# A change to a kernel

A Trainium2 kernel in raw Bass. Each change is traced through the code before it is run; then its result is given, and at the end why.

## The inputs

The reference program's inputs, by name, type and shape:

~~~text
x: float32 [2, 1024, 2048]
ctx_4096: float32 [2, 2048, 2048]
L0_xattn_x1_scale: float32 [1]
L0_xattn_x1_zp: float32 [1]
L0_xattn_x2_scale: float32 [1]
L0_xattn_x2_zp: float32 [1]
L0_ffn_codebooks: float32 [32, 128, 64]
L0_ffn_bias: float32 [2048]
L0_ffn_ln_weight: float32 [32]
L0_ffn_codes: int32 [32, 2048]
L0_ffn_centroids: int32 [32, 32]
~~~

## The kernel

This version passes the check below. Parts that the changes do not touch are left out, as marked.

~~~python
from contextlib import ExitStack
import numpy as np
import concourse.bass as bass
from concourse import mybir
ALU = mybir.AluOpType
ACT = mybir.ActivationFunctionType
AX = mybir.AxisListType
F32 = mybir.dt.float32
F16 = mybir.dt.float16
U8 = mybir.dt.uint8
I32 = mybir.dt.int32
P = 128
NB = 512
EPS = 1e-5
X_SCALE = 256.0
W_TOP = 2.0 ** 14
TINY = 2.0 ** -100
def wait(engine, semaphore, value):
    if not (isinstance(value, int) and value <= 0):
        engine.wait_ge(semaphore, value)
class Tile:
    def __init__(self, t, half=None, odd=None):
        self.t = t
        self.half = t // 2 if half is None else half
        self.odd = t % 2 if odd is None else odd
def xattn_ffn(nc, x, ctx, s1, z1, s2, z2, codebooks, bias, lnw, codes, centroids, out):
    B, S, D = x.shape
    K, N = ctx.shape[1], ctx.shape[2]
    C, J, SUB = codebooks.shape
    O = codes.shape[1]
    NCL = centroids.shape[1]
    T = B * S // P
    TB = T // B
    KP = K // (2 * P)
    KT = D // P
    OB = O // NB
    G = KT // 4
# ... lines 38 to 41 left out
    x1_dram = nc.dram_tensor("x1_spill", [T, P, D], F32).ap()
    xT_dram = nc.dram_tensor("x2T_spill", [T + 1, P, D], F32).ap()
    codes_dram = nc.dram_tensor("codes_u8", [OB, C, NB], U8).ap()
    cent_dram = nc.dram_tensor("centroids_u8", [C, NCL], U8).ap()
    with ExitStack() as es:
        def sb(name, shape, dt):
            return es.enter_context(nc.sbuf_tensor(name, shape, dt))
        def sem(name):
            return es.enter_context(nc.semaphore(name))
        r_big = sb("r_big", [P, 3 * KT * 2 * NB], F16)
        r_x = sb("r_x", [P, 2 * D], F32)
        r_x1 = sb("r_x1", [P, D], F32)
# ... lines 54 to 56 left out
        r_q1T = sb("r_q1T", [P, 2 * K], F16)
        w0 = sb("w0", [P, KT, 2, NB], F16)
        q1 = sb("q1", [P, K], U8)
        cbh = sb("cbh", [P, C, SUB], F16)
        cbl = sb("cbl", [P, C, SUB], F16)
        id16 = sb("id16", [P, P], F16)
        id32 = sb("id32", [P, P], F32)
        cw = sb("cw", [P, KT, 2 * NCL], F16)
# ... lines 65 to 71 left out
        sv = sb("sv", [P, 32], F32)
        q2 = r_big[:, 0:KP * 2 * N].rearrange("p (k e n) -> p k e n", k=KP, e=2)
        c8 = r_big[:, KP * 2 * N:].bitcast(U8).rearrange("p (k e n) -> p k e n", k=KP, e=2)
        codes0 = r_big[:, KP * 2 * N:KP * 2 * N + C * NB // 2].bitcast(U8)
        hot0 = [r_big[:, KP * 2 * N + C * NB // 2 + h * 2 * NB:][:, 0:2 * NB] for h in range(8)]
        xt = [r_x[:, 0:D], r_x[:, D:2 * D]]
        x1 = r_x1[:, :]
        x2 = r_x2[:, :]
        xT = r_xT[:, :].rearrange("p (v k t) -> p v k t", v=2, k=KT)
        stage = [region.rearrange("p (e n) -> p e n", e=2)
                 for region in (r_ctx[:, 0:N], r_ctx[:, N:2 * N], r_xT[:, :].bitcast(F32), r_x1[:, :])]
        q1T = [r_q1T[:, h * K:(h + 1) * K] for h in range(2)]
        cb32 = r_x1[:, :].rearrange("p (c s) -> p c s", c=C)
        codes32 = r_xT[0:C, :].bitcast(I32)
        cent32 = r_ctx[0:C, 0:NCL].bitcast(I32)
        codes8 = r_q1T[0:C, K:K + O // 2].bitcast(U8)
        cent8 = stats2[0:C, :, :].rearrange("p a b -> p (a b)").bitcast(U8)[:, 0:NCL]
        cent8_b = scores[:, :, :].rearrange("p a b -> p (a b)").bitcast(U8)[:, 0:C * NCL]
        cent_hot = r_q1T[:, K + O // 2:K + O // 2 + C * NCL]
        w123 = r_big[:, :].rearrange("p (w n) -> p w n", n=2 * NB)
        xo = [r_x[:, h * 3 * NB:(h + 1) * 3 * NB] for h in range(2)]
        y_u = r_x[:, 6 * NB:7 * NB]
        y_v = r_x[:, 7 * NB:8 * NB]
        bias_b = r_x1[:, :]
        xTin = [r_ctx[:, h * D:(h + 1) * D].bitcast(F16).rearrange("p (v k t) -> p v k t", v=2, k=KT)
                for h in range(2)]
        hot = [r_q1T[:, h * 2 * NB:(h + 1) * 2 * NB] for h in range(2)]
        code_g = [region.bitcast(U8) for region in (r_q1T[:, K:2 * K], r_xT[:, 0:D])]
        sm = [r_x2[:, h * T * NCL:(h + 1) * T * NCL].rearrange("p (t k) -> p t k", t=T) for h in range(3)]
        sm_col = [r_x2[:, 3 * T * NCL + h * T:3 * T * NCL + (h + 1) * T] for h in range(4)]
        def col(i, n=1):
            return sv[:, i:i + n]
# ... lines 104 to 106 left out
        eps_c, mhalf, lane = col(13), col(14), col(15)
        wmax, wscale, winv = col(16), col(17), col(18)
# ... lines 109 to 111 left out
        t1, fence = col(30), col(31)
        act_fence = sb("act_fence", [P, 4], F32)
        credits = sb("credits", [P, 4], F32)
        wpow = sb("wpow", [P, 2], F32)
        half_c = sb("half_c", [P, T], F32)
        ps = es.enter_context(nc.psum_tensor("ps", [P, 8, NB], F32))
        q_ps = ps[:, 4, :].bitcast(F16).rearrange("p (k t) -> p k t", k=KP)
        x_ps = [ps[:, 5, :], ps[:, 6, :]]
        s_ps = ps[:, 7, :]
        cw_ps = ps[:, 0:2, :].rearrange("p a b -> p (a b)").rearrange("p (k n) -> p k n", k=KT)
        w_ps = [ps[:, 4:6, :], ps[:, 6:8, :]]
        w0_ps = [ps[:, 0:2, :], ps[:, 3:5, :]]
        consts_loaded = sem("consts_loaded")
        cb_loaded = sem("cb_loaded")
        codes_loaded = sem("codes_loaded")
        cent_loaded = sem("cent_loaded")
        codes8_ready = sem("codes8_ready")
        cent8_ready = sem("cent8_ready")
        codes_stored = sem("codes_stored")
        cent_stored = sem("cent_stored")
        codes0_loaded = sem("codes0_loaded")
        cent_b_loaded = sem("cent_b_loaded")
        pool_consts = sem("pool_consts")
# ... lines 135 to 138 left out
        w_abs = sem("w_absmax")
        w_all = sem("w_absmax_all")
        w_scaled = sem("w_scale_steps")
        cbh_ready = sem("cbh_ready")
        cbl_ready = sem("cbl_ready")
        cent_hot_ready = sem("cent_hot_ready")
        cw_done = sem("cw_done")
        cw_ready = sem("cw_ready")
# ... lines 147 to 157 left out
        mv1_ready = sem("mv1_ready")
        ln1_var, ln1_rstd, ln1_scale, ln1_prod, ln1_ready = [
            sem(f"ln1_{n}") for n in ("var", "rstd", "scale", "prod", "ready")]
# ... lines 161 to 172 left out
        lo_ready = sem("lo_ready")
# ... lines 174 to 198 left out
        def stage_of(b, k, h):
            if b == 0:
                return k % 2 * 2 + h, k // 2 + 1
            return h, k + (KP // 2 + 1)
        def q2_by_dve(b, k, h):
            return h == 0 if b else k == KP - 1
        HALVES = [(b, k, h) for b in range(B) for k in range(KP) for h in range(2)]
        def q2_wait(engine, b, k, h):
            dve = q2_by_dve(b, k, h)
            upto = HALVES[:HALVES.index((b, k, h)) + 1]
            engine.wait_ge(q2_dve if dve else q2_act, sum(q2_by_dve(*i) == dve for i in upto))
        def q2_free(engine, k):
            if k < KP - 2:
                engine.wait_ge(q2_used, k + 1)
            else:
                engine.wait_ge(main_done, 4 * TB)
        W0_DVE = (3, 4, 6, 10, 12)
        def w0_wait(engine, c):
            dve = c in W0_DVE
            engine.wait_ge(w0_dve if dve else w0_act, sum((i in W0_DVE) == dve for i in range(c + 1)))
        def walk(engine, tile, first, last):
            pairs = (last - first + 1) // 2
            with engine.Fori(0, pairs) as i:
                tile(Tile(i * 2 + first, i + first // 2, first % 2))
                tile(Tile(i * 2 + (first + 1), i + (first + 1) // 2, (first + 1) % 2))
        @block.sync
        def _(sp):
            def load_x(t, h):
                cols = slice(h * D // 2, (h + 1) * D // 2)
                sp.dma_start(xt[t.odd][:, cols], x_v[t.t][:, cols]).then_inc(x_loaded[t.odd][h], 16)
            def load_ctx(b, k, h):
                if b == 0:
                    wait(sp, c8_ready, (k - 2) * 2 + h + 1 if k >= 2 else 0)
                else:
                    first = isinstance(k, int) and k == 0
                    sp.wait_ge(c8_ready, (KP - 2) * 2 + h + 1 if first else (KP + k - 1) * 2 + h + 1)
                i = stage_of(b, k, h)[0]
                sp.dma_start(stage[i], ctx_v[b][k, h]).then_inc(ctx_loaded[i], 16)
            load_x(Tile(0), 0)
            load_x(Tile(0), 1)
            for c, src in ((s1_c, s1), (s2_c, s2), (z1_c, z1), (z2_c, z2), (lnw_b[:, :], lnw)):
                sp.dma_start(c, src.partition_broadcast(P)).then_inc(consts_loaded, 16)
            sp.dma_start(codes32, codes).then_inc(codes_loaded, 16)
            sp.dma_start(cent32, centroids).then_inc(cent_loaded, 16)
            sp.dma_start(cb32, codebooks.rearrange("c j s -> j c s")).then_inc(cb_loaded, 16)
            sp.wait_ge(codes8_ready, 1)
            sp.dma_start(codes_dram.rearrange("b c n -> c b n"),
                         codes8.rearrange("c (b n) -> c b n", b=OB)).then_inc(codes_stored, 16)
            sp.wait_ge(cent8_ready, 1)
            sp.dma_start(cent_dram, cent8).then_inc(cent_stored, 16)
            load_ctx(0, 0, 0)
            load_ctx(0, 0, 1)
            sp.wait_ge(cent_stored, 16)
            sp.dma_start(cent8_b, cent_dram.rearrange("c k -> (c k)").partition_broadcast(P)).then_inc(cent_b_loaded, 16)
            for k in range(1, KP):
                load_ctx(0, k, 0)
                if k == 1:
                    sp.wait_ge(cbl_ready, 1)
                load_ctx(0, k, 1)
                if k == 2:
                    load_x(Tile(1), 0)
                    load_x(Tile(1), 1)
            def halves(t, more_x, at_once):
                for h in range(2):
                    sp.wait_ge(x1_written, t.t * 4 + (2 * h + 2))
                    if more_x:
                        load_x(Tile(t.t + 2, t.half + 1, t.odd), h)
                    store_x1(t, h)
                    if h == int(at_once) and not (isinstance(t.t, int) and t.t == 0):
                        store_xT(t, -1)
            def tile(t, more_ctx=False, more_x=True, at_once=False):
                if more_ctx:
                    load_ctx(1, t.t, 0)
                    load_ctx(1, t.t, 1)
                halves(t, more_x, at_once)
            def store_x1(t, h):
                cols = slice(h * D // 2, (h + 1) * D // 2)
                sp.dma_start(x1_dram[t.t][:, cols], x1[:, cols]).then_inc(x1_stored, 16)
            def load_xT(t):
                sp.dma_start(r_ctx[:, t.odd * D:(t.odd + 1) * D], xT_dram[t.t + 1]).then_inc(xT_loaded[t.odd], 16)
            def load_codes(g):
                odd = g.odd
                wait(sp, hot_ready, (g.t - 1) * 4)
                sp.dma_start(code_g[odd], codes_dram.rearrange("b (g c) n -> (b g) (c n)", c=8)[g.t + 4]
                             .partition_broadcast(P)).then_inc(group_loaded[odd], 16)
            def store_xT(t, d):
                sp.wait_ge(lo_ready, (t.t + d) * 4 + 4)
                sp.dma_start(xT_dram[t.t + (d + 1)], r_xT[:, :].bitcast(F32)).then_inc(xT_stored, 16)
            tile(Tile(0), more_ctx=True, at_once=True)
# ... lines 288 to 297 left out
            q2_wait(sp, 1, KP - 1, 1)
            sp.wait_ge(codes_stored, 16)
            sp.dma_start(codes0, codes_dram[0].rearrange("c n -> (c n)").partition_broadcast(P)).then_inc(codes0_loaded, 16)
            tile(Tile(14), more_x=False)
# ... lines 302 to 311 left out
            def load_x1(t, stored, blocks):
                wait(sp, out_stored[t.odd], stored)
                sp.dma_start(xo[t.odd][:, 0:len(blocks) * NB],
                             x1_dram[t.t][:, blocks[0] * NB:(blocks[-1] + 1) * NB]).then_inc(xo_loaded[t.odd], 16)
            def step2(t, products, stored, blocks, group=None):
                if group is not None:
                    load_codes(group)
                sp.wait_ge(y_done, products)
                load_xT(t)
                load_x1(t, stored, blocks)
            def store(t, n_out, blocks):
                for n, ob in enumerate(blocks):
                    sp.wait_ge(out_ready, n_out + n + 1)
                    sp.dma_start(out_v[t.t][:, ob * NB:(ob + 1) * NB], xo[t.odd][:, n * NB:(n + 1) * NB]).then_inc(out_stored[t.odd], 16)
# ... lines 326 to 357 left out
        def _(pool):
            nc.gpsimd.memset(id32[:, :], 0.0).then_inc(ids_cleared, 1)
            nc.gpsimd.memset(eps_c, EPS)
            nc.gpsimd.memset(mhalf, -0.5)
# ... lines 362 to 364 left out
            nc.gpsimd.iota(lane, [[0, 1]], base=0, channel_multiplier=1,
                           allow_small_or_imprecise_dtypes=True).then_inc(pool_consts, 1)
            pool.wait_ge(ids_cleared, 1)
            nc.gpsimd.affine_select(out=id32[:, :], in_=id32[:, :], compare_op=ALU.not_equal, fill=1.0, base=0,
                                    pattern=[[-1, P]], channel_multiplier=1).then_inc(id32_ready, 1)
            pool.wait_ge(pool_consts, 1)
            def ln1(t):
                pool.wait_ge(mv1_ready, t.t + 1)
                nc.gpsimd.tensor_tensor(v1, mv1[:, 1:2], eps_c, ALU.add).then_inc(ln1_var, 1)
                pool.wait_ge(ln1_var, t.t + 1)
                nc.gpsimd.tensor_tensor(r1, v1, mhalf, ALU.pow).then_inc(ln1_rstd, 1)
                pool.wait_ge(ln1_rstd, t.t + 1)
                wait(pool, q1_ready, t.t)
                nc.gpsimd.tensor_tensor(ab1[:, 0:2], r1.to_broadcast([P, 2]), rs_pm, ALU.mult).then_inc(ln1_scale, 1)
                pool.wait_ge(ln1_scale, t.t + 1)
                nc.gpsimd.tensor_tensor(t1, mv1[:, 0:1], ab1[:, 1:2], ALU.mult).then_inc(ln1_prod, 1)
                pool.wait_ge(ln1_prod, t.t + 1)
                nc.gpsimd.tensor_tensor(ab1[:, 2:3], t1, z1_c, ALU.add).then_inc(ln1_ready, 1)
            def ln2(t):
                pool.wait_ge(mv2_ready, t.t + 1)
                nc.gpsimd.tensor_tensor(v2, mv2[:, 1:2], eps_c, ALU.add).then_inc(ln2_var, 1)
                pool.wait_ge(ln2_var, t.t + 1)
                nc.gpsimd.tensor_tensor(r2, v2, mhalf, ALU.pow).then_inc(ln2_rstd, 1)
                pool.wait_ge(ln2_rstd, t.t + 1)
                wait(pool, x2_ready, t.t)
                nc.gpsimd.tensor_tensor(ab2[:, 0:2], r2.to_broadcast([P, 2]), xs_pm, ALU.mult).then_inc(ln2_scale, 1)
                pool.wait_ge(ln2_scale, t.t + 1)
                nc.gpsimd.tensor_tensor(ab2[:, 2:3], mv2[:, 0:1], ab2[:, 1:2], ALU.mult).then_inc(ln2_ready, 1)
            pool.wait_ge(scalars, 4)
            ln1(Tile(0))
            pool.wait_ge(w_abs, 1)
            nc.gpsimd.partition_all_reduce(wmax, wpow[:, 0:1], P, bass.bass_isa.ReduceOp.max).then_inc(w_all, 1)
            def tile(t):
                ln1(Tile(t.t + 1))
                ln2(t)
            ln1(Tile(1))
            ln2(Tile(0))
            walk(pool, tile, 1, 6)
            tile(Tile(7))
            tile(Tile(8))
            walk(pool, tile, 9, 14)
            ln2(Tile(15))
            pool.wait_ge(soft_var, 1)
            nc.gpsimd.tensor_tensor(sm_col[2], sm_col[1], half_c[:, :], ALU.pow).then_inc(soft_rstd, 1)
            pool.wait_ge(masks_part, 1)
            nc.gpsimd.partition_all_reduce(cmask[:, :], lnw_b[:, :], P, bass.bass_isa.ReduceOp.max).then_inc(masks_ready, 1)
        @block.scalar
        def _(act):
            def quantise(t):
                act.wait_ge(x_loaded[t.odd][0], t.half * 16 + 16)
                act.wait_ge(x_loaded[t.odd][1], t.half * 16 + 16)
                act.wait_ge(ln1_ready, t.t + 1)
                wait(act, q1_turned, t.t)
                nc.scalar.activation(q1[:, :], xt[t.odd], ACT.Identity, bias=ab1[:, 2:3],
                                     scale=ab1[:, 0:1]).then_inc(q1_ready, 1)
            def drain_q1T(t):
                act.wait_ge(q1_turned, t.t + 1)
                wait(act, main_done, t.t * 4 - 4)
                nc.scalar.activation(q1T[t.odd], ps[:, 4, :].bitcast(U8), ACT.Identity, bias=nz1).then_inc(q1T_ready, 1)
            def normalise(t):
                act.wait_ge(ln2_ready, t.t + 1)
                nc.scalar.activation(x2, x1, ACT.Identity, bias=ab2[:, 2:3], scale=ab2[:, 0:1]).then_inc(x2_ready, 1)
            def drain_hi(t, g):
                act.wait_ge(x2_turned, t.t * 4 + (g + 1))
                if g == 0:
                    wait(act, xT_stored, t.t * 16)
                nc.scalar.activation(xT[:, 0, 4 * g:4 * g + 4, :], x_ps[g % 2].rearrange("p (k t) -> p k t", k=4),
                                     ACT.Copy).then_inc(hi_ready, 1)
            def widen(b, k, h):
                act.wait_ge(c8_ready, (b * KP + k) * 2 + h + 1)
                if b == 1:
                    q2_free(act, k)
                cols = slice(h * N // 2, (h + 1) * N // 2)
                nc.scalar.activation(q2[:, k, :, cols], c8[:, k, :, cols], ACT.Identity, bias=nz2).then_inc(q2_act, 1)
            act.wait_ge(id32_ready, 1)
            nc.scalar.activation(id16[:, :], id32[:, :], ACT.Copy).then_inc(id16_ready, 1)
            act.wait_ge(scalars, 4)
            quantise(Tile(0))
            act.wait_ge(cbl_ready, 1)
            drain_q1T(Tile(0))
            act.wait_ge(cw_done, 1)
            nc.scalar.activation(cw[:, :, :], cw_ps, ACT.Copy).then_inc(cw_ready, 1)
            for k in range(KP):
                for h in range(2):
                    if not q2_by_dve(0, k, h):
                        widen(0, k, h)
                if k == 4:
                    quantise(Tile(1))
            act.wait_ge(codes_stored, 16)
            act.wait_ge(cw_done, 1)
            drain_q1T(Tile(1))
            def tile(t, last=False):
                before = Tile(t.t - 1, None if isinstance(t.t, int) else 0, 1 - t.odd)
                normalise(before)
                drain_hi(before, 0)
                drain_hi(before, 1)
                if not last:
                    quantise(Tile(t.t + 1, t.half + t.odd, 1 - t.odd))
                drain_hi(before, 2)
                drain_hi(before, 3)
                if not last:
                    drain_q1T(Tile(t.t + 1, t.half + t.odd, 1 - t.odd))
            tile(Tile(1))
            walk(act, tile, 2, 5)
            tile(Tile(6))
            mine = [(k, h) for k in range(KP) for h in range(2) if not q2_by_dve(1, k, h)]
            normalise(Tile(6))
            widen(1, *mine[0])
            drain_hi(Tile(6), 0)
            drain_hi(Tile(6), 1)
            widen(1, *mine[1])
            quantise(Tile(8))
            widen(1, *mine[2])
# ... lines 478 to 493 left out
            tile(Tile(15), last=True)
            def drain_w0(first, last):
                for c in range(first, last + 1):
                    if c not in W0_DVE:
                        act.wait_ge(w0_built, c + 1)
                        nc.scalar.activation(w0[:, c, :, :], w0_ps[c % 2], ACT.Copy).then_inc(w0_act, 1)
            drain_w0(0, 2)
            normalise(Tile(15))
# ... lines 502 to 507 left out
            drain_w0(12, 15)
            act.wait_ge(soft_shifted, 1)
            nc.scalar.activation(sm[0], sm[1], ACT.Exp).then_inc(soft_exp, 1)
            act.wait_ge(main_done, 4 * T)
            with act.Fori(0, 3) as i:
                for w in range(KT):
                    act.wait_ge(w_built, i * 16 + (w + 1))
                    nc.scalar.copy(act_fence[:, w % 4:w % 4 + 1], eps_c)
                    nc.scalar.activation(w123[:, bass.ds(i * 16 + w, 1), :].rearrange("p a n -> p (a n)"),
                                         w_ps[w % 2].rearrange("p a n -> p (a n)"),
                                         ACT.Copy).then_inc(w_drained, 1)
        @block.tensor
        def _(pe):
            def turn_q1(t):
                pe.wait_ge(q1_ready, t.t + 1)
                wait(pe, q1T_ready, t.t)
                pairs = q1[:, :].bitcast(F16)
                for k in range(KP):
                    mm = pe.transpose(q_ps[:, k, :], pairs[:, k * P:(k + 1) * P], id16[:, :])
                mm.then_inc(q1_turned, 1)
            def turn_x2(t, g):
                if g == 0:
                    pe.wait_ge(x2_ready, t.t + 1)
                if g >= 2:
                    pe.wait_ge(lo_ready, t.t * 4 + (g - 1))
                for k in range(4):
                    mm = pe.transpose(x_ps[g % 2][:, k * P:(k + 1) * P],
                                      x2[:, (4 * g + k) * P:(4 * g + k + 1) * P], id32[:, :])
                mm.then_inc(x2_turned, 1)
            def score(t):
                pe.wait_ge(lo_ready, t.t * 4 + 4)
                for k in range(KT):
                    pe.matmul(s_ps[:, 0:2 * NCL], xT[:, 0, k, :], cw[:, k, :], start=(k == 0), stop=False)
                for k in range(KT):
                    mm = pe.matmul(s_ps[:, 0:NCL], xT[:, 1, k, :], cw[:, k, 0:NCL], start=False, stop=(k == KT - 1))
                mm.then_inc(score_done, 1)
            def product(t, k, e, n):
                lhs = q1T[t.odd].rearrange("p (k t e) -> p k t e", k=KP, e=2)
                return pe.matmul(ps[:, n, :], lhs[:, k, :, e], q2[:, k, e, n * NB:(n + 1) * NB],
                                 start=(k == 0 and e == 0), stop=(k == KP - 1 and e == 1))
            USUAL = ((1, 7), (2, 7), (3, 4), (3, 7))
            LATE = ((2, 3), (3, 2), (3, 5), (4, 0))
            def tile(t, last=False, steps=USUAL):
                before = Tile(t.t - 1, 0, 1 - t.odd)
                pe.wait_ge(q1T_ready, t.t + 1)
                for n in range(4):
                    wait(pe, x1_written, t.t * 4 + (n - 3))
                    for k in range(KP):
                        if (n, k) == steps[0]:
                            turn_x2(before, 0)
                            turn_x2(before, 1)
                        if (n, k) == steps[1]:
                            turn_x2(before, 2)
                            turn_x2(before, 3)
                        if (n, k) == steps[2] and not last:
                            turn_q1(Tile(t.t + 1, 0, 1 - t.odd))
                        if last and (n, k) == (3, 6):
                            chunk_of_w0(0)
                        if (n, k) == steps[3]:
                            score(before)
                        for e in range(2):
                            mm = product(t, k, e, n)
                    mm.then_inc(main_done, 1)
                if steps[3] == (4, 0):
                    score(before)
            def tile_by_pairs(t, groups, between, ready):
                pe.wait_ge(q1T_ready, t.t + 1)
                for group in groups:
                    for n in range(4):
                        between(group[0], n)
                        if group[0] == 0:
                            wait(pe, x1_written, t.t * 4 + (n - 3))
                        for k in group:
                            if n % 2 == 0:
                                ready(k, n // 2)
                            for e in range(2):
                                mm = product(t, k, e, n)
                        if group[-1] == KP - 1:
                            mm.then_inc(main_done, 1)
                    if t.t == TB - 1 and group[-1] < KP - 1:
                        mm.then_inc(q2_used, len(group))
            def build(w, c, banks, one_hot, signal):
                for v, cb in ((0, cbh), (1, cbl)):
                    for e in range(2):
                        mm = pe.matmul(banks[e * SUB:(e + 1) * SUB, v, :], cb[:, 2 * c + e, :],
                                       one_hot[:, e * NB:(e + 1) * NB], start=True, stop=True)
                mm.then_inc(signal, 1)
            def chunk_of_w0(c):
                pe.wait_ge(hot0_ready, c + 1)
                if c == 0:
                    pe.wait_ge(x1_written, 4 * T - 2)
                if c == 1:
                    pe.wait_ge(x1_written, 4 * T)
                    pe.wait_ge(q1T_ready, T)
                if c >= 2:
                    w0_wait(pe, c - 2)
                build(c, c, w0_ps[c % 2], hot0[c % 8], w0_built)
            pe.wait_ge(id16_ready, 1)
            turn_q1(Tile(0))
            pe.wait_ge(cbh_ready, 1)
            pe.wait_ge(cbl_ready, 1)
            pe.wait_ge(cent_hot_ready, 1)
            for k in range(KT):
                for v, cb in ((0, cbh), (1, cbl)):
                    for e in range(2):
                        mm = pe.matmul(cw_ps[e * SUB:(e + 1) * SUB, k, v * NCL:(v + 1) * NCL], cb[:, 2 * k + e, :],
                                       cent_hot[:, (2 * k + e) * NCL:(2 * k + e + 1) * NCL], start=True, stop=True,
                                       skip_group_check=True)
            mm.then_inc(cw_done, 1)
            def between_0(k, n):
                if n > 0:
                    return
                if k == 0:
                    pe.wait_ge(cw_ready, 1)
                if k == 6:
                    turn_q1(Tile(1))
            tile_by_pairs(Tile(0), [[k] for k in range(KP)], between_0, lambda k, h: q2_wait(pe, 0, k, h))
            tile(Tile(1), steps=LATE)
            walk(pe, tile, 2, 5)
            tile(Tile(6))
            def between_7(k, n):
                if (k, n) == (4, 0):
                    turn_x2(Tile(6), 0)
                    turn_x2(Tile(6), 1)
                if (k, n) == (6, 0):
                    turn_x2(Tile(6), 2)
                    turn_x2(Tile(6), 3)
                    turn_q1(Tile(8))
            tile_by_pairs(Tile(7), [[0], [1], [2], [3], [4], [5], [6, 7]], between_7, lambda k, h: None)
            score(Tile(6))
            def between_8(k, n):
                if (k, n) == (5, 0):
                    turn_x2(Tile(7), 0)
                    turn_x2(Tile(7), 1)
                if (k, n) == (6, 1):
                    turn_x2(Tile(7), 2)
                    turn_x2(Tile(7), 3)
                if (k, n) == (6, 2):
                    turn_q1(Tile(9))
            tile_by_pairs(Tile(8), [[0, 1, 2, 3], [4], [5], [6, 7]], between_8, lambda k, h: q2_wait(pe, 1, k, h))
            score(Tile(7))
            tile(Tile(9), steps=LATE)
            walk(pe, tile, 10, 13)
            tile(Tile(14))
            tile(Tile(15), last=True)
            def y_block(xin, w, bank, before_k=None):
                for k in range(KT):
                    if before_k is not None:
                        before_k(k)
                    pe.matmul(ps[:, bank, :], xin[:, 0, k, :], w(k, 0), start=(k == 0), stop=False)
                    pe.matmul(ps[:, bank, :], xin[:, 0, k, :], w(k, 1), start=False, stop=False)
                    mm = pe.matmul(ps[:, bank, :], xin[:, 1, k, :], w(k, 0), start=False, stop=(k == KT - 1))
                mm.then_inc(y_done, 1)
            def w0_part(k, v):
                return w0[:, k, v, :]
            def build_w0(k):
                for c in range(1 if k == 0 else k + 2, min(k + 3, KT)):
                    chunk_of_w0(c)
                if k == 6:
                    turn_x2(Tile(15), 0)
                    turn_x2(Tile(15), 1)
                if k == 9:
                    turn_x2(Tile(15), 2)
                    turn_x2(Tile(15), 3)
                if k == 13:
                    score(Tile(15))
                w0_wait(pe, k)
# ... lines 675 to 685 left out
                    def between(k, i=i, j=j):
                        if k < 6 or k % 3:
                            return
                        c = k // 3 - 2
                        pe.wait_ge(hot_ready, i * 16 + (4 * j + c + 1))
                        pe.wait_ge(w_drained, i * 16 + (4 * j + c + 1))
                        build(None, 4 * j + c, w_ps[c % 2], hot[c % 2], w_built)
                    y_block(xTin[t.odd], w0_part, t.odd, between)
            for t in (Tile(14), Tile(15)):
                pe.wait_ge(xT_loaded[t.odd], 16 * 8)
                pe.wait_ge(y_biased, t.t - 1)
                y_block(xTin[t.odd], w0_part, t.odd)
            pe.wait_ge(w_drained, 2 + 3 * KT)
            with pe.Fori(0, T // 2) as i:
                for j in range(2):
# ... lines 701 to 706 left out
        def _(dve):
            def bn1(t):
                for n in range(4):
                    if n % 2 == 0:
                        dve.wait_ge(x_loaded[t.odd][n // 2], t.half * 16 + 16)
                    bn = nc.vector.bn_stats(stats1[:, n, :], xt[t.odd][:, n * NB:(n + 1) * NB])
                bn.then_inc(st1_done, 1)
                dve.wait_ge(st1_done, t.t + 1)
                nc.vector.memset(fence, 0.0)
                nc.vector.bn_aggr(mv1, stats1[:, :, :]).then_inc(mv1_ready, 1)
            def quantise_ctx(b, k, h):
                i, n = stage_of(b, k, h)
                dve.wait_ge(ctx_loaded[i], n * 16)
                if b == 1:
                    if isinstance(k, int):
                        q2_wait(dve, 0, k, h)
                    else:
                        dve.wait_ge(q2_act, k * 2 + (h + 1))
                slot = c8[:, k, :, :] if isinstance(k, int) else c8[:, bass.ds(k, 1), :, :].rearrange("p a e n -> p (a e) n")
                nc.vector.tensor_scalar(slot[:, :, h * N // 2:(h + 1) * N // 2], stage[i], rs[:, 1:2], z2_c,
                                        ALU.mult, ALU.add).then_inc(c8_ready, 1)
            def residual(t, n):
                cols = slice(n * NB, (n + 1) * NB)
                dve.wait_ge(main_done, t.t * 4 + (n + 1))
                if n == 0:
                    wait(dve, x1_stored, t.t * 32)
                    wait(dve, x2_ready, t.t)
                nc.vector.scalar_tensor_tensor(x1[:, cols], ps[:, n, :], ss, xt[t.odd][:, cols],
                                               ALU.mult, ALU.add).then_inc(x1_written, 1)
                dve.wait_ge(x1_written, t.t * 4 + (n + 1))
                bn = nc.vector.bn_stats(stats2[:, n, :], x1[:, cols])
                if n == 3:
                    bn.then_inc(st2_done, 1)
                    dve.wait_ge(st2_done, t.t + 1)
                    nc.vector.memset(fence, 0.0)
                    nc.vector.bn_aggr(mv2, stats2[:, :, :]).then_inc(mv2_ready, 1)
            def drain_lo(t, g):
                dve.wait_ge(hi_ready, t.t * 4 + (g + 1))
                nc.vector.tensor_tensor(xT[:, 1, 4 * g:4 * g + 4, :], x_ps[g % 2].rearrange("p (k t) -> p k t", k=4),
                                        xT[:, 0, 4 * g:4 * g + 4, :], ALU.subtract).then_inc(lo_ready, 1)
            def keep_score(t):
                dve.wait_ge(score_done, t.t + 1)
                nc.vector.tensor_copy(score_lo[:, :], s_ps[:, NCL:2 * NCL]).then_inc(score_lo_out, 1)
                dve.wait_ge(score_lo_out, t.t + 1)
                where = scores[:, t.t, :] if isinstance(t.t, int) else scores[:, bass.ds(t.t, 1), :].rearrange("p a k -> p (a k)")
                nc.vector.tensor_tensor(where, s_ps[:, 0:NCL], score_lo[:, :], ALU.add).then_inc(score_kept, 1)
            def widen(b, k, h):
                dve.wait_ge(c8_ready, (b * KP + k) * 2 + h + 1)
                if b == 1:
                    q2_free(dve, k)
                cols = slice(h * N // 2, (h + 1) * N // 2)
                nc.vector.tensor_scalar(q2[:, k, :, cols], c8[:, k, :, cols], nz2, None, ALU.add).then_inc(q2_dve, 1)
            dve.wait_ge(consts_loaded, 16 * 5)
            nc.vector.reciprocal(rs, sv[:, 0:2]).then_inc(scalars, 1)
            nc.vector.tensor_tensor(ss, s1_c, s2_c, ALU.mult)
            nc.vector.tensor_scalar(sv[:, 7:9], sv[:, 2:4], -1.0, None, ALU.mult).then_inc(scalars, 1)
            dve.wait_ge(scalars, 2)
            nc.vector.tensor_copy(rs_pm[:, 0:1], rs[:, 0:1]).then_inc(scalars, 1)
            nc.vector.tensor_scalar(rs_pm[:, 1:2], rs[:, 0:1], -1.0, None, ALU.mult).then_inc(scalars, 1)
            dve.wait_ge(codes_loaded, 16)
            nc.vector.tensor_copy(codes8, codes32).then_inc(codes8_ready, 1)
            dve.wait_ge(cent_loaded, 16)
            nc.vector.tensor_copy(cent8, cent32).then_inc(cent8_ready, 1)
            bn1(Tile(0))
            dve.wait_ge(cb_loaded, 16)
            nc.vector.tensor_reduce(wpow[:, 0:1], cb32, AX.XY, ALU.max, apply_absolute_value=True).then_inc(w_abs, 1)
            dve.wait_ge(w_all, 1)
            nc.vector.tensor_scalar(wpow[:, 1:2], wmax, TINY, None, ALU.max).then_inc(w_scaled, 1)
            dve.wait_ge(w_scaled, 1)
            nc.vector.tensor_scalar(wpow[:, 0:1].bitcast(I32), wpow[:, 1:2].bitcast(I32), 0x7F800000, None,
                                    ALU.bitwise_and).then_inc(w_scaled, 1)
            dve.wait_ge(w_scaled, 2)
            nc.vector.tensor_scalar(winv, wpow[:, 0:1], 1.0 / (W_TOP * X_SCALE), None, ALU.mult)
            nc.vector.reciprocal(wpow[:, 1:2], wpow[:, 0:1]).then_inc(w_scaled, 1)
            dve.wait_ge(w_scaled, 3)
            nc.vector.tensor_scalar(wscale, wpow[:, 1:2], W_TOP, None, ALU.mult).then_inc(w_scaled, 1)
            dve.wait_ge(w_scaled, 4)
            nc.vector.tensor_scalar(cbh[:, :, :], cb32, wscale, None, ALU.mult).then_inc(cbh_ready, 1)
            dve.wait_ge(cbh_ready, 1)
            nc.vector.scalar_tensor_tensor(cbl[:, :, :].rearrange("p c s -> p (c s)"), r_x1[:, :], wscale,
                                           cbh[:, :, :].rearrange("p c s -> p (c s)"),
                                           ALU.mult, ALU.subtract).then_inc(cbl_ready, 1)
            dve.wait_ge(cent_b_loaded, 16)
            dve.wait_ge(pool_consts, 1)
            nc.vector.tensor_scalar(cent_hot, cent8_b, lane, None, ALU.is_equal).then_inc(cent_hot_ready, 1)
            for k in range(KP):
                quantise_ctx(0, k, 0)
                quantise_ctx(0, k, 1)
                if k == 4:
                    bn1(Tile(1))
            widen(0, 7, 0)
            widen(0, 7, 1)
            dve.wait_ge(c8_ready, 2 * KP)
            for n in range(4):
                residual(Tile(0), n)
            quantise_ctx(1, 0, 0)
            quantise_ctx(1, 0, 1)
            def tile(t, more_ctx=False, last=False):
                before = Tile(t.t - 1, 0, 1 - t.odd)
                if not last:
                    bn1(Tile(t.t + 1, t.half + t.odd, 1 - t.odd))
                residual(t, 0)
                drain_lo(before, 0)
                drain_lo(before, 1)
                if more_ctx:
                    quantise_ctx(1, t.t, 0)
                residual(t, 1)
                drain_lo(before, 2)
                drain_lo(before, 3)
                if more_ctx:
                    quantise_ctx(1, t.t, 1)
                residual(t, 2)
                keep_score(before)
                residual(t, 3)
            walk(dve, lambda t: tile(t, more_ctx=True), 1, 6)
            bn1(Tile(8))
            widen(1, 0, 0)
            widen(1, 1, 0)
            drain_lo(Tile(6), 0)
            drain_lo(Tile(6), 1)
            quantise_ctx(1, 7, 0)
            widen(1, 2, 0)
            quantise_ctx(1, 7, 1)
            widen(1, 3, 0)
# ... lines 831 to 845 left out
            walk(dve, lambda t: tile(t), 9, 14)
            def hots0(first, last):
                for c in range(first, last + 1):
                    wait(dve, w0_built, c - 7)
                    nc.vector.tensor_scalar(hot0[c % 8], codes0[:, 2 * c * NB:(2 * c + 2) * NB], lane, None,
                                            ALU.is_equal).then_inc(hot0_ready, 1)
            def drain_w0(c):
                dve.wait_ge(w0_built, c + 1)
                nc.vector.tensor_copy(w0[:, c, :, :], w0_ps[c % 2]).then_inc(w0_dve, 1)
            residual(Tile(15), 0)
            drain_lo(Tile(14), 0)
# ... lines 857 to 882 left out
            def hot_chunk(w):
                cols = slice(2 * (w % 4) * NB, (2 * (w % 4) + 2) * NB)
                nc.vector.tensor_scalar(hot[w % 2], code_g[w // 4 % 2][:, cols], lane, None,
                                        ALU.is_equal).then_inc(hot_ready, 1)
            def first_hots():
                dve.wait_ge(group_loaded[0], 16)
                hot_chunk(0)
                hot_chunk(1)
            step = [0]
            def link(ins):
                step[0] += 1
                ins.then_inc(soft, 1)
                dve.wait_ge(soft, step[0])
            def over(c):
                return c.unsqueeze(2).to_broadcast([P, T, NCL])
# ... lines 898 to 933 left out
            def write(t, n_done, loaded, where):
                dve.wait_ge(xo_loaded[t.odd], loaded)
                nc.vector.tensor_tensor(where, y_v, where, ALU.add).then_inc(out_ready, 1)
            for t in (Tile(0), Tile(1)):
                write(t, t.t, 16, finish(t, t.t, 0, 0, 2 + t.odd, early=True))
            def four_tiles(i, last=False):
                for j in range(4):
                    for c in range(4):
                        w = 4 * j + c + 2
                        if last and w >= 16:
                            continue
                        if c == 2:
                            dve.wait_ge(group_loaded[(j + 1) % 2], i * 32 + ((j + 1) // 2 * 16 + 16))
                        dve.wait_ge(w_built, i * 16 + (w - 1))
                        hot_chunk(w)
                    t = Tile(i * 4 + (2 + j), i * 2 + (2 + j) // 2, j % 2)
                    write(t, t.t, t.half * 16 + 16, finish(t, t.t, 0, 0, t.odd))
# ... lines 951 to 962 left out
_INS = ["x", "ctx_4096", "L0_xattn_x1_scale", "L0_xattn_x1_zp", "L0_xattn_x2_scale", "L0_xattn_x2_zp",
        "L0_ffn_codebooks", "L0_ffn_bias", "L0_ffn_ln_weight", "L0_ffn_codes", "L0_ffn_centroids"]
def kernel(**inputs):
# ... lines 966 to 969 left out
    for name in _INS:
        a = np.ascontiguousarray(inputs[name])
        arrays[f"in_{name}"] = a
        args.append(nc.dram_tensor(f"in_{name}", a.shape, mybir.dt.from_np(a.dtype), kind="ExternalInput").ap())
    shape = np.shape(inputs["x"])
    args.append(nc.dram_tensor("out_0", shape, F32, kind="ExternalOutput").ap())
# ... lines 976 to 979 left out
~~~

## The check

Each version is built for the chip and then run in the instruction-level simulator with its race detector on. The run must end, and the outputs must be finite and agree with the reference within bounds. A version can fail by a data race, a semaphore race, a deadlock, NaN or inf, wrong values, a read of memory that it has not written, or a refusal by the build. The simulator fills memory that was never written with NaN and refuses most reads of bytes that still belong to an earlier tile.

## Change 1, to the kernel above

~~~diff
--- before.py
+++ after.py
@@ -81,13 +81,15 @@
         stage = [region.rearrange("p (e n) -> p e n", e=2)
                  for region in (r_ctx[:, 0:N], r_ctx[:, N:2 * N], r_xT[:, :].bitcast(F32), r_x1[:, :])]
         q1T = [r_q1T[:, h * K:(h + 1) * K] for h in range(2)]
-        cb32 = r_x1[:, :].rearrange("p (c s) -> p c s", c=C)
+        w0_flat = w0[:, :, :, :].rearrange("p k v n -> p (k v n)")
+        cb32_flat = w0_flat[:, 0:2 * C * SUB].bitcast(F32)
+        cb32 = cb32_flat.rearrange("p (c s) -> p c s", c=C)
         codes32 = r_xT[0:C, :].bitcast(I32)
         cent32 = r_ctx[0:C, 0:NCL].bitcast(I32)
-        codes8 = r_q1T[0:C, K:K + O // 2].bitcast(U8)
+        codes8 = w0_flat[0:C, 2 * C * SUB:2 * C * SUB + O // 2].bitcast(U8)
         cent8 = stats2[0:C, :, :].rearrange("p a b -> p (a b)").bitcast(U8)[:, 0:NCL]
         cent8_b = scores[:, :, :].rearrange("p a b -> p (a b)").bitcast(U8)[:, 0:C * NCL]
-        cent_hot = r_q1T[:, K + O // 2:K + O // 2 + C * NCL]
+        cent_hot = w0_flat[:, 2 * C * SUB + O // 2:2 * C * SUB + O // 2 + C * NCL]
         w123 = r_big[:, :].rearrange("p (w n) -> p w n", n=2 * NB)
         xo = [r_x[:, h * 3 * NB:(h + 1) * 3 * NB] for h in range(2)]
         y_u = r_x[:, 6 * NB:7 * NB]
@@ -118,7 +120,7 @@
         q_ps = ps[:, 4, :].bitcast(F16).rearrange("p (k t) -> p k t", k=KP)
         x_ps = [ps[:, 5, :], ps[:, 6, :]]
         s_ps = ps[:, 7, :]
-        cw_ps = ps[:, 0:2, :].rearrange("p a b -> p (a b)").rearrange("p (k n) -> p k n", k=KT)
+        cw_ps = ps[:, 5:7, :].rearrange("p a b -> p (a b)").rearrange("p (k n) -> p k n", k=KT)
         w_ps = [ps[:, 4:6, :], ps[:, 6:8, :]]
         w0_ps = [ps[:, 0:2, :], ps[:, 3:5, :]]
         consts_loaded = sem("consts_loaded")
@@ -240,7 +242,6 @@
                 sp.dma_start(c, src.partition_broadcast(P)).then_inc(consts_loaded, 16)
             sp.dma_start(codes32, codes).then_inc(codes_loaded, 16)
             sp.dma_start(cent32, centroids).then_inc(cent_loaded, 16)
-            sp.dma_start(cb32, codebooks.rearrange("c j s -> j c s")).then_inc(cb_loaded, 16)
             sp.wait_ge(codes8_ready, 1)
             sp.dma_start(codes_dram.rearrange("b c n -> c b n"),
                          codes8.rearrange("c (b n) -> c b n", b=OB)).then_inc(codes_stored, 16)
@@ -252,12 +253,11 @@
             sp.dma_start(cent8_b, cent_dram.rearrange("c k -> (c k)").partition_broadcast(P)).then_inc(cent_b_loaded, 16)
             for k in range(1, KP):
                 load_ctx(0, k, 0)
-                if k == 1:
-                    sp.wait_ge(cbl_ready, 1)
                 load_ctx(0, k, 1)
                 if k == 2:
                     load_x(Tile(1), 0)
                     load_x(Tile(1), 1)
+            sp.dma_start(cb32, codebooks.rearrange("c j s -> j c s")).then_inc(cb_loaded, 16)
             def halves(t, more_x, at_once):
                 for h in range(2):
                     sp.wait_ge(x1_written, t.t * 4 + (2 * h + 2))
@@ -392,13 +392,13 @@
                 nc.gpsimd.tensor_tensor(ab2[:, 2:3], mv2[:, 0:1], ab2[:, 1:2], ALU.mult).then_inc(ln2_ready, 1)
             pool.wait_ge(scalars, 4)
             ln1(Tile(0))
-            pool.wait_ge(w_abs, 1)
-            nc.gpsimd.partition_all_reduce(wmax, wpow[:, 0:1], P, bass.bass_isa.ReduceOp.max).then_inc(w_all, 1)
             def tile(t):
                 ln1(Tile(t.t + 1))
                 ln2(t)
             ln1(Tile(1))
             ln2(Tile(0))
+            pool.wait_ge(w_abs, 1)
+            nc.gpsimd.partition_all_reduce(wmax, wpow[:, 0:1], P, bass.bass_isa.ReduceOp.max).then_inc(w_all, 1)
             walk(pool, tile, 1, 6)
             tile(Tile(7))
             tile(Tile(8))
@@ -440,18 +440,13 @@
             nc.scalar.activation(id16[:, :], id32[:, :], ACT.Copy).then_inc(id16_ready, 1)
             act.wait_ge(scalars, 4)
             quantise(Tile(0))
-            act.wait_ge(cbl_ready, 1)
             drain_q1T(Tile(0))
-            act.wait_ge(cw_done, 1)
-            nc.scalar.activation(cw[:, :, :], cw_ps, ACT.Copy).then_inc(cw_ready, 1)
             for k in range(KP):
                 for h in range(2):
                     if not q2_by_dve(0, k, h):
                         widen(0, k, h)
                 if k == 4:
                     quantise(Tile(1))
-            act.wait_ge(codes_stored, 16)
-            act.wait_ge(cw_done, 1)
             drain_q1T(Tile(1))
             def tile(t, last=False):
                 before = Tile(t.t - 1, None if isinstance(t.t, int) else 0, 1 - t.odd)
@@ -465,6 +460,8 @@
                 if not last:
                     drain_q1T(Tile(t.t + 1, t.half + t.odd, 1 - t.odd))
             tile(Tile(1))
+            act.wait_ge(cw_done, 1)
+            nc.scalar.activation(cw[:, :, :], cw_ps, ACT.Copy).then_inc(cw_ready, 1)
             walk(act, tile, 2, 5)
             tile(Tile(6))
             mine = [(k, h) for k in range(KP) for h in range(2) if not q2_by_dve(1, k, h)]
@@ -547,7 +544,7 @@
                                  start=(k == 0 and e == 0), stop=(k == KP - 1 and e == 1))
             USUAL = ((1, 7), (2, 7), (3, 4), (3, 7))
             LATE = ((2, 3), (3, 2), (3, 5), (4, 0))
-            def tile(t, last=False, steps=USUAL):
+            def tile(t, last=False, steps=USUAL, extra=(None, None)):
                 before = Tile(t.t - 1, 0, 1 - t.odd)
                 pe.wait_ge(q1T_ready, t.t + 1)
                 for n in range(4):
@@ -561,8 +558,8 @@
                             turn_x2(before, 3)
                         if (n, k) == steps[2] and not last:
                             turn_q1(Tile(t.t + 1, 0, 1 - t.odd))
-                        if last and (n, k) == (3, 6):
-                            chunk_of_w0(0)
+                        if (n, k) == extra[0]:
+                            extra[1]()
                         if (n, k) == steps[3]:
                             score(before)
                         for e in range(2):
@@ -604,27 +601,29 @@
                 build(c, c, w0_ps[c % 2], hot0[c % 8], w0_built)
             pe.wait_ge(id16_ready, 1)
             turn_q1(Tile(0))
-            pe.wait_ge(cbh_ready, 1)
-            pe.wait_ge(cbl_ready, 1)
-            pe.wait_ge(cent_hot_ready, 1)
-            for k in range(KT):
-                for v, cb in ((0, cbh), (1, cbl)):
-                    for e in range(2):
-                        mm = pe.matmul(cw_ps[e * SUB:(e + 1) * SUB, k, v * NCL:(v + 1) * NCL], cb[:, 2 * k + e, :],
-                                       cent_hot[:, (2 * k + e) * NCL:(2 * k + e + 1) * NCL], start=True, stop=True,
-                                       skip_group_check=True)
-            mm.then_inc(cw_done, 1)
+            def centroid_weights():
+                pe.wait_ge(lo_ready, 4)
+                pe.wait_ge(cbh_ready, 1)
+                pe.wait_ge(cbl_ready, 1)
+                pe.wait_ge(cent_hot_ready, 1)
+                for k in range(KT):
+                    for v, cb in ((0, cbh), (1, cbl)):
+                        for e in range(2):
+                            mm = pe.matmul(cw_ps[e * SUB:(e + 1) * SUB, k, v * NCL:(v + 1) * NCL], cb[:, 2 * k + e, :],
+                                           cent_hot[:, (2 * k + e) * NCL:(2 * k + e + 1) * NCL], start=True, stop=True,
+                                           skip_group_check=True)
+                mm.then_inc(cw_done, 1)
             def between_0(k, n):
                 if n > 0:
                     return
-                if k == 0:
-                    pe.wait_ge(cw_ready, 1)
                 if k == 6:
                     turn_q1(Tile(1))
             tile_by_pairs(Tile(0), [[k] for k in range(KP)], between_0, lambda k, h: q2_wait(pe, 0, k, h))
-            tile(Tile(1), steps=LATE)
-            walk(pe, tile, 2, 5)
-            tile(Tile(6))
+            tile(Tile(1), steps=LATE[0:3] + (None,))
+            centroid_weights()
+            pe.wait_ge(cw_ready, 1)
+            tile(Tile(2), extra=((0, 4), lambda: score(Tile(0))))
+            walk(pe, tile, 3, 6)
             def between_7(k, n):
                 if (k, n) == (4, 0):
                     turn_x2(Tile(6), 0)
@@ -649,7 +648,7 @@
             tile(Tile(9), steps=LATE)
             walk(pe, tile, 10, 13)
             tile(Tile(14))
-            tile(Tile(15), last=True)
+            tile(Tile(15), last=True, extra=((3, 6), lambda: chunk_of_w0(0)))
             def y_block(xin, w, bank, before_k=None):
                 for k in range(KT):
                     if before_k is not None:
@@ -768,37 +767,42 @@
             dve.wait_ge(cent_loaded, 16)
             nc.vector.tensor_copy(cent8, cent32).then_inc(cent8_ready, 1)
             bn1(Tile(0))
-            dve.wait_ge(cb_loaded, 16)
-            nc.vector.tensor_reduce(wpow[:, 0:1], cb32, AX.XY, ALU.max, apply_absolute_value=True).then_inc(w_abs, 1)
-            dve.wait_ge(w_all, 1)
-            nc.vector.tensor_scalar(wpow[:, 1:2], wmax, TINY, None, ALU.max).then_inc(w_scaled, 1)
-            dve.wait_ge(w_scaled, 1)
-            nc.vector.tensor_scalar(wpow[:, 0:1].bitcast(I32), wpow[:, 1:2].bitcast(I32), 0x7F800000, None,
-                                    ALU.bitwise_and).then_inc(w_scaled, 1)
-            dve.wait_ge(w_scaled, 2)
-            nc.vector.tensor_scalar(winv, wpow[:, 0:1], 1.0 / (W_TOP * X_SCALE), None, ALU.mult)
-            nc.vector.reciprocal(wpow[:, 1:2], wpow[:, 0:1]).then_inc(w_scaled, 1)
-            dve.wait_ge(w_scaled, 3)
-            nc.vector.tensor_scalar(wscale, wpow[:, 1:2], W_TOP, None, ALU.mult).then_inc(w_scaled, 1)
-            dve.wait_ge(w_scaled, 4)
-            nc.vector.tensor_scalar(cbh[:, :, :], cb32, wscale, None, ALU.mult).then_inc(cbh_ready, 1)
-            dve.wait_ge(cbh_ready, 1)
-            nc.vector.scalar_tensor_tensor(cbl[:, :, :].rearrange("p c s -> p (c s)"), r_x1[:, :], wscale,
-                                           cbh[:, :, :].rearrange("p c s -> p (c s)"),
-                                           ALU.mult, ALU.subtract).then_inc(cbl_ready, 1)
-            dve.wait_ge(cent_b_loaded, 16)
-            dve.wait_ge(pool_consts, 1)
-            nc.vector.tensor_scalar(cent_hot, cent8_b, lane, None, ALU.is_equal).then_inc(cent_hot_ready, 1)
+            def codebooks_absmax():
+                dve.wait_ge(cb_loaded, 16)
+                nc.vector.tensor_reduce(wpow[:, 0:1], cb32, AX.XY, ALU.max, apply_absolute_value=True).then_inc(w_abs, 1)
+            def codebooks_hi():
+                dve.wait_ge(w_all, 1)
+                nc.vector.tensor_scalar(wpow[:, 1:2], wmax, TINY, None, ALU.max).then_inc(w_scaled, 1)
+                dve.wait_ge(w_scaled, 1)
+                nc.vector.tensor_scalar(wpow[:, 0:1].bitcast(I32), wpow[:, 1:2].bitcast(I32), 0x7F800000, None,
+                                        ALU.bitwise_and).then_inc(w_scaled, 1)
+                dve.wait_ge(w_scaled, 2)
+                nc.vector.tensor_scalar(winv, wpow[:, 0:1], 1.0 / (W_TOP * X_SCALE), None, ALU.mult)
+                nc.vector.reciprocal(wpow[:, 1:2], wpow[:, 0:1]).then_inc(w_scaled, 1)
+                dve.wait_ge(w_scaled, 3)
+                nc.vector.tensor_scalar(wscale, wpow[:, 1:2], W_TOP, None, ALU.mult).then_inc(w_scaled, 1)
+                dve.wait_ge(w_scaled, 4)
+                nc.vector.tensor_scalar(cbh[:, :, :], cb32, wscale, None, ALU.mult).then_inc(cbh_ready, 1)
+            def codebooks_lo():
+                dve.wait_ge(cbh_ready, 1)
+                nc.vector.scalar_tensor_tensor(cbl[:, :, :].rearrange("p c s -> p (c s)"), cb32_flat, wscale,
+                                               cbh[:, :, :].rearrange("p c s -> p (c s)"),
+                                               ALU.mult, ALU.subtract).then_inc(cbl_ready, 1)
+                dve.wait_ge(cent_b_loaded, 16)
+                dve.wait_ge(pool_consts, 1)
+                nc.vector.tensor_scalar(cent_hot, cent8_b, lane, None, ALU.is_equal).then_inc(cent_hot_ready, 1)
             for k in range(KP):
                 quantise_ctx(0, k, 0)
                 quantise_ctx(0, k, 1)
                 if k == 4:
+                    dve.wait_ge(ln1_ready, 1)
                     bn1(Tile(1))
             widen(0, 7, 0)
             widen(0, 7, 1)
             dve.wait_ge(c8_ready, 2 * KP)
             for n in range(4):
                 residual(Tile(0), n)
+            codebooks_absmax()
             quantise_ctx(1, 0, 0)
             quantise_ctx(1, 0, 1)
             def tile(t, more_ctx=False, last=False):
@@ -818,7 +822,33 @@
                 residual(t, 2)
                 keep_score(before)
                 residual(t, 3)
-            walk(dve, lambda t: tile(t, more_ctx=True), 1, 6)
+            bn1(Tile(2))
+            residual(Tile(1), 0)
+            drain_lo(Tile(0), 0)
+            drain_lo(Tile(0), 1)
+            codebooks_hi()
+            quantise_ctx(1, 1, 0)
+            residual(Tile(1), 1)
+            drain_lo(Tile(0), 2)
+            drain_lo(Tile(0), 3)
+            codebooks_lo()
+            quantise_ctx(1, 1, 1)
+            residual(Tile(1), 2)
+            residual(Tile(1), 3)
+            bn1(Tile(3))
+            residual(Tile(2), 0)
+            keep_score(Tile(0))
+            drain_lo(Tile(1), 0)
+            drain_lo(Tile(1), 1)
+            quantise_ctx(1, 2, 0)
+            residual(Tile(2), 1)
+            drain_lo(Tile(1), 2)
+            drain_lo(Tile(1), 3)
+            quantise_ctx(1, 2, 1)
+            residual(Tile(2), 2)
+            keep_score(Tile(1))
+            residual(Tile(2), 3)
+            walk(dve, lambda t: tile(t, more_ctx=True), 3, 6)
             bn1(Tile(8))
             widen(1, 0, 0)
             widen(1, 1, 0)
~~~

### Trace

1. Hunks, in order.
   - `cb32`, `codes8` and `cent_hot` move from `r_x1`/`r_q1T` into `w0`, through `w0_flat`.
   - `cw_ps` moves from PSUM banks 0-1 to 5-6.
   - sync: the `cb32` load moves behind the batch-0 ctx loads, and `wait_ge(cbl_ready, 1)` goes.
   - pool: `partition_all_reduce` moves behind `ln2(Tile(0))`.
   - scalar: waits on `cbl_ready`, `codes_stored` and `cw_done` go, and the `cw` drain moves behind `tile(Tile(1))`.
   - tensor: new `extra` argument, `centroid_weights()` after tile 1, score(0) at (0,4) of tile 2, and the loop becomes 3..6.
   - vector: codebook work is split in three, bn1(1) gains a `ln1_ready` wait, tiles 1 and 2 are unrolled, and the loop becomes 3..6.

2. Sizes. `build` indexes `2 * c + e` for 16 chunks, so C=32 and SUB=64. Banks 0-1 held KT*2*NCL = 1024 columns, so NCL=32. `w0` has 16*2*512 = 16384 fp16 per partition. `cb32` takes 0:4096 (2048 fp32), `codes8` 4096:5120 and `cent_hot` 5120:6144. These are disjoint, no SBUF is added, and the starts are multiples of 4 bytes within `w0`. `cb32_flat` is [P, 2048] fp32, matching the flattened `cbh` and `cbl`.

3. Does a later `w0` write overtake a scratch reader? `w0[:,0..3]` covers `cb32`, `w0[:,4]` covers `codes8` and `w0[:,5]` covers `cent_hot`. Drains wait on `w0_built`. PE posts it after `hot0_ready` and, in its own order, after the centroid matmuls. The DVE readers of `cb32` precede `cbl_ready`, which PE awaited. For `codes8`, sync has `sp.wait_ge(codes_stored, 16)` before it loads `codes0`, from which `hot0` is built. The DVE wait on `codes0_loaded` lies in left-out lines that the diff does not touch. Closed by that chain.

4. Are the vacated buffers safe? `r_x1` is now only stage 3 in the prologue, so load_ctx(0,1,1) has no earlier occupant. The residual's first write to x1 follows `dve.wait_ge(c8_ready, 2 * KP)`. `r_q1T[:, K:2K]` has no occupant before `drain_q1T(Tile(1))`, so dropping the waits on `codes_stored` and `cw_done` exposes nothing there.

5. `cent8` lies in `stats2`. DVE formerly waited on `cent_b_loaded` before the first residual, and that wait now follows residual(0). Can `bn_stats(stats2...)` overwrite `cent8` while its DMA reads it? Sync executes `sp.wait_ge(cent_stored, 16)` before it issues load_ctx(0,1,0). DVE's quantise_ctx(0,1,0) waits for that load on `ctx_loaded[2]`, before any residual. A full 16 means that the load landed, as the Trainium skill's DMA page states, and its issue came after `cent_stored`. Ordered.

6. `cent8_b` lies in `scores`. The first write to `scores` is keep_score(0), now in tile 2. It waits on `score_done` 1, which needs `cw_ready`, `cw_done` and `cent_hot_ready`. The read of `cent8_b` is finished by then. A keep_score left in tile 1 would have broken this, but the unrolled tile 1 has none.

7. `mv1`: formerly the `w_all` wait kept bn1(1) behind Pool's ln1(0). Now `dve.wait_ge(ln1_ready, 1)` stands before `bn1(Tile(1))`, and ln1(0) posts it from its last instruction, after both `mv1` reads. It cannot block, since ln1(0) needs only `scalars` 4 and `mv1_ready` 1. bn1(2) follows residual(0), whose `main_done` needs turn_q1(1), hence `q1_ready` 2 and `ln1_ready` 2. bn1(3) follows `main_done` 8, which needs turn_q1(2) and `ln1_ready` 3.

8. Codebook scale chain. absmax runs after residual(0,3), and `cb_loaded` needs only sync's last batch-0 load (`c8_ready` 12). Pool passes ln1(1) and ln2(0), then w_abs, and posts `w_all`. DVE needs `w_all` only in `codebooks_hi`. wpow[0] is rewritten after `w_all`, so Pool's read is over. RAW steps keep their `w_scaled` waits 1 to 4, and `codebooks_lo` waits on `cbh_ready`. `wpow` and `wscale` have DVE completion waits between dependent ops, as the skill's Vector page demands for a same-engine read after write.

9. Progress through tile 1.
   - PE: (2,3) needs `x2_ready` 1, and (3,2) needs `lo_ready` 1 and 2. DVE gives these after residual(1,0) at `main_done` 5, before `codebooks_hi`.
   - turn_q1(2) at (3,5) needs `q1_ready` 3. Pool's ln1(2) follows the all-reduce, which needs only absmax, and bn1(2) is early on DVE.
   - Act: hi(0,0), hi(0,1), quantise(2), hi(0,2), hi(0,3), then `drain_q1T(2)` with `q1_turned` 3 and `main_done` 4.
   - DVE: lo(0,2) and lo(0,3) come after residual(1,1) at `main_done` 6, then `codebooks_lo`.
   - Sync: `x1_written` 6 and 8 and `lo_ready` 4, all produced by DVE without needing the loads behind them. quantise_ctx(1,1,h) waits for load number 6 of stage h, issued at `c8_ready` 17 and 18.
   No cycle.

10. Centroid step. PE awaits `lo_ready` 4, `cbh_ready`, `cbl_ready` and `cent_hot_ready`, all posted by DVE before residual(1,2). It posts `cw_done`, Act copies after its tile(1), and PE waits for `cw_ready` before tile 2. normalise(1) comes after the copy, and PE needs it only at (1,7) of tile 2. DVE's residual(2,0) needs `x2_ready` 2, `x1_stored` 64 and `main_done` 9, none of which depends on a later DVE instruction.

11. Banks 5-6. Before the centroid matmuls, `lo_ready` 4 means that DVE finished the last `x_ps` read, and each lo waited for its hi. Only Act reads them next. DVE's lo(1,0) waits on `hi_ready` 5, issued by Act after the `cw` copy, and turn_x2(1) follows `cw_ready`. So no two engines share a bank. Each matmul is a single `start=True, stop=True` group on its own columns of one partition half. Clearing the bank's written-bits leaves the data, per the skill's PSUM page, so no sum is lost. All 16*64 columns on both partition halves are written before the copy. Banks 0-3 no longer hold `cw_ps`, so dropping the `cw_ready` wait of tile 0 is sound.

12. score(0) at (0,4) of tile 2. Is `xT` still tile 0's? hi(1,0) needs `x2_turned` 5, posted by turn_x2(1,0) at (1,7), and matmuls complete in program order. `s_ps`: score(1) at (3,7) waits on `lo_ready` 8, while keep_score(0) precedes lo(1,0) on DVE's FIFO, and its first read is awaited through `score_lo_out`. Does the second read complete by then? It starts before four more drains and residual(2,1). The increments to 8 follow it in order on that engine. keep_score(1) sits after residual(2,2) and awaits `score_done` 2, which PE posts without `main_done` 12 being consumed. No cycle.

13. Loops. `walk(pe, tile, 3, 6)` makes 2 trips: (3,4) and (5,6), with odd parities 1,0 and halves 1,2 first. The DVE loop is the same. First trip: quantise_ctx(1,3,0) awaits stage load 8 and `q2_act` 7. Last: k=6, `q2_act` 13 and 14. Unrolled k=1 gives `q2_wait` 3 and k=2 gives 5, which equals the symbolic k*2+1. Counts of `score_kept`, `lo_ready` and `x1_written` after tile 2 are 2, 8 and 12, as before.

14. Python names. `steps[3]` is None, equal to neither (n,k) nor (4,0). The `extra` default compares None. Tile 15 keeps `chunk_of_w0(0)` at (3,6) before the (3,7) score. `chunk_of_w0` is defined before the call. `w0` exists before `w0_flat`.

15. Weighing. No fault was found. The riskiest accesses are `bn_stats` over `cent8`, closed by sync's `cent_stored` wait ahead of the awaited ctx load, and `cw_ps` in banks 5-6, closed by `pe.wait_ge(lo_ready, 4)` and `pe.wait_ge(cw_ready, 1)`. Left-out lines (sync tiles, the wait on `codes0_loaded`) keep some doubt. The forecast is a pass.

Verdict before the run: it passes the check (chance of passing: 88 in 100).

### Result

The version passed the check.

## Why change 1 passed

A near version failed with a data race:

~~~text
RaceCondition: Single-core race (core 0)
WRITE(sv) without proper synchronization with prior op READ(sv) which is Pool instruction #14, but this WRITE is only synchronized with Pool instructions through #4.
Prior Instruction I-612 :  PL TensorTensor wait:S[mv1_ready]>=1 out=[dt.float32@sv_set+23:[[32, 128], [1, 1]]] in=[dt.float32@sv_set+20:[[32, 128], [1, 1]], dt.float32@sv_set+13:[[32, 128], [1, 1]]] op=AluOpType.add  update:S[ln1_var]++1
Current Instruction I-4199 : DVE BNStatsAggregate out=[dt.float32@sv_set+19:[[32, 128], [1, 2]]] in=[dt.float32@stats1_set:[[24, 128], [1, 24]]]  update:S[mv1_ready]++1
~~~

From that version to this one:

~~~diff
--- before.py
+++ after.py
@@ -796,4 +796,5 @@
                 quantise_ctx(0, k, 1)
                 if k == 4:
+                    dve.wait_ge(ln1_ready, 1)
                     bn1(Tile(1))
             widen(0, 7, 0)
~~~

The tightest place is `mv1`, one buffer reused by every tile. `bn1(Tile(1))` rewrites it through `bn_aggr(mv1, ...)` on the Vector engine, while Pool's `ln1(Tile(0))` reads `mv1[:, 1:2]` and `mv1[:, 0:1]`.

In the kernel before the change, `dve.wait_ge(w_all, 1)` stood ahead of `bn1(Tile(1))`. Pool issued the all-reduce that posts `w_all` after `ln1(Tile(0))`, whose steps are chained by waits, so both reads were over. The change moves that wait into `codebooks_hi`, long after `bn1(Tile(1))`.

The near version lacks only `dve.wait_ge(ln1_ready, 1)`. Its message names the pair: `DVE BNStatsAggregate` writing two elements at `sv_set+19`, and Pool's add reading `sv_set+20` behind `mv1_ready>=1`. The write was ordered only after Pool instructions through #4, and the read is #14. With the line, `ln1_ready` comes from the last instruction of `ln1(Tile(0))`, which itself waited for `ln1_prod`, so both reads have finished.

The deciding rule comes from the message and the code: a write on one engine needs a semaphore path from another engine's earlier read of the same bytes. The simulator pass shows this for the checker; a chip run is not run.

The trace in hindsight. The forecast was right. Step 7 decided it: it names the lost protection of `w_all` and the new wait, which the near version's message confirms. One slip there, harmless: "ln1(0) needs only `scalars` 4 and `mv1_ready` 1"; Pool also passes `ids_cleared` 1 and `pool_consts` 1, both posted by Pool itself. A second harmless slip is in step 6, "A keep_score left in tile 1 would have broken this": in its usual place, behind `residual(Tile(1), 2)`, it would still follow `codebooks_lo` on the Vector engine and still wait for `score_done` 1, so the read of `cent8_b` would be over there too. The other numbers recount as written, among them `c8_ready` 12, 17 and 18, load number 6, and `lo_ready` 8. Step 15 ranked `cent8` and `cw_ps` as riskiest and left `mv1` out of that list. Steps 3 and 9 rested partly on left-out lines, the `codes0_loaded` wait and later sync tiles; the pass settles those doubts for the checker.

To carry over. When a change moves a cross-engine wait later, list the buffer reuses it ordered by side effect, such as a statistics buffer rewritten for the next tile, and find for each a wait that shows the reader's last step complete, directly or through a chain of waits, before the next write.
